# A change to a kernel

A Trainium2 kernel in Tile for eight cores. Each change is traced through the code before it is run; then its result is given, and at the end why.

## The inputs

From the reference program:

~~~python
kernel_name = 'mk_seq_postln_d1_jaxref_r4_80ed1f'
_drawn_inputs = setup_float32
def setup_float32(seed: int=0):
    np.random.seed(seed)
    _w = jnp.asarray
    def _L0_attn_setup():
        import jax, jax.numpy as jnp
        import numpy as np
        N_HEADS = 16
        WINDOW = 128
        EPS = 1e-06
        NEG_INF = -1e+30
        def _l2norm(t):
            n = jnp.sqrt(jnp.sum(t * t, axis=-1, keepdims=True))
            return t / jnp.maximum(n, EPS)
        key = jax.random.key(0)
        ks = jax.random.split(key, 5)
        B, T, D = (2, 512, 256)
        scale = 1.0 / np.sqrt(D)
        return {'x': jax.random.normal(ks[0], (B, T, D), dtype=jnp.float32), 'Wq': jax.random.normal(ks[1], (D, D), dtype=jnp.float32) * scale, 'Wk': jax.random.normal(ks[2], (D, D), dtype=jnp.float32) * scale, 'Wv': jax.random.normal(ks[3], (D, D), dtype=jnp.float32) * scale, 'Wo': jax.random.normal(ks[4], (D, D), dtype=jnp.float32) * scale}
    _L0_attn_in = _L0_attn_setup()
    def _L0_ffn_setup():
        import jax, jax.numpy as jnp
        import numpy as np
        def _binarize(w):
            alpha = jax.lax.stop_gradient(jnp.mean(jnp.abs(w), axis=1, keepdims=True))
            bw = alpha * jnp.sign(w)
            return w + jax.lax.stop_gradient(bw - w)
        key = jax.random.key(0)
        k1, k2, k3, k4, k5 = jax.random.split(key, 5)
        D, H = (256, 1024)
        x = jax.random.normal(k1, (64, 196, D), dtype=jnp.float32)
        w1 = jax.random.normal(k2, (H, D), dtype=jnp.float32) * 0.02
        b1 = jax.random.normal(k3, (H,), dtype=jnp.float32) * 0.02
        w2 = jax.random.normal(k4, (D, H), dtype=jnp.float32) * 0.02
        b2 = jax.random.normal(k5, (D,), dtype=jnp.float32) * 0.02
        return {'x': x, 'w1': w1, 'b1': b1, 'w2': w2, 'b2': b2}
    _L0_ffn_in = _L0_ffn_setup()
    _d = {'L0_attn_x': _L0_attn_in['x'], 'L0_attn_Wq': _L0_attn_in['Wq'], 'L0_attn_Wk': _L0_attn_in['Wk'], 'L0_attn_Wv': _L0_attn_in['Wv'], 'L0_attn_Wo': _L0_attn_in['Wo'], 'L0_ffn_w1': _L0_ffn_in['w1'], 'L0_ffn_b1': _L0_ffn_in['b1'], 'L0_ffn_w2': _L0_ffn_in['w2'], 'L0_ffn_b2': _L0_ffn_in['b2']}
    _x0 = _d['L0_attn_x']
    _d['L0_attn_x'] = jax.random.normal(jax.random.fold_in(jax.random.key(0), 1), (1, 4096, 256), dtype=_x0.dtype)
    del _x0
    return _d
def setup_float32(seed=0):
    import zlib
    import numpy as np
    out = dict(_drawn_inputs(seed))
    spreads = {}
    factors = {'L0_ffn_b1': 8.0, 'L0_ffn_b2': 2.923}
    for name, (base, spread) in spreads.items():
        noise = np.random.default_rng([zlib.crc32(name.encode()), seed]).standard_normal(out[name].shape)
        drawn = base * np.exp(spread * noise) if base else spread * noise
        out[name] = jnp.asarray(drawn.astype(out[name].dtype))
    for name, factor in factors.items():
        out[name] = (out[name] * factor).astype(out[name].dtype)
    return out
def setup_inputs():
    return {k: jnp.asarray(v).astype(jnp.bfloat16) for k, v in setup_float32(0).items()}
~~~

## The kernel

This version passes the check below.

~~~python
import numpy as np
import ml_dtypes
import concourse.bass as bass
from concourse import mybir
from concourse.libnrt import PhysicalAddress, get_dma_mask_from_physical, logical_to_physical_core_id
BF = mybir.dt.bfloat16
F32 = mybir.dt.float32
I32 = mybir.dt.int32
ACT = mybir.ActivationFunctionType
ALU = mybir.AluOpType
AX = mybir.AxisListType
ALL = ("core_a", "core_b", "hbm")
GROUPS = [list(range(8))]
POOL_TILES = (4, 8, 12)
def input_shard_spec():
    return {"L0_ffn_w1": (ALL, None), "L0_ffn_w2": (None, ALL)}
def _consts():
    bf = ml_dtypes.bfloat16
    p = np.arange(128)
    ident = np.eye(128, dtype=np.float32)
    blk = (p[:, None] // 16 == np.arange(32)[None, :] % 8).astype(np.float32)
    spread = [(p[:, None] - 32 * i == p[None, :] // 16).astype(np.float32) for i in range(4)]
    c1 = np.concatenate([ident, blk], 1).astype(bf)
    c2 = np.concatenate(spread, 1).astype(bf)
    base = np.linspace(0.0, 1.0, 16, dtype=np.float32)
    slopes = np.power(np.float32(2.0), -(np.float32(8.0) * base)).astype(np.float64)
    col = np.arange(128)
    m = np.zeros((128, 16, 2, 128))
    for i in range(2):
        rel = 128 * i + p[:, None] - col[None, :]
        ok = (rel >= 0) & (rel < 128)
        alibi = -slopes[None, :, None] * np.where(ok, rel, 0)[:, None, :]
        m[:, :, i, :] = np.exp(alibi) * ok[:, None, :]
    lim = np.repeat(p[:, None] // 16 == np.arange(8)[None, :], 128, axis=1).astype(bf)
    flag = np.ones((8, 128, 1), np.float32)
    flag[7] = 0
    m = m.reshape(128, 4, 4, 2, 128).transpose(0, 1, 3, 2, 4)
    return c1, c2, m.reshape(128, 16 * 256).astype(bf), lim, flag
def kernel(tc, ins, outs):
    nc = tc.nc
    x, out = ins["L0_attn_x"], outs[0]
    c1, c2, mk, lm, fl = _consts()
    c1_d = nc.inline_tensor(c1, "c_pack1")
    c2_d = nc.inline_tensor(c2, "c_pack2")
    mk_d = nc.inline_tensor(mk, "c_mask")
    lm_d = nc.inline_tensor(lm, "c_lim")
    fl_d = nc.inline_tensor(fl, "c_flag")
    pid = nc.sync.partition_id()
    xf = x.rearrange("a t d -> (a t) d")
    with (
        tc.sbuf_pool(name="sb", bufs=1) as sb,
        tc.sbuf_pool(name="wk", bufs=3) as wk,
        tc.psum_pool(name="ps", bufs=1) as ps,
    ):
        cpk = sb.tile([128, 160], BF, name="cpk")
        cpk2 = sb.tile([128, 512], BF, name="cpk2")
        msk = sb.tile([128, 16, 256], BF, name="msk")
        lim = sb.tile([128, 8, 128], BF, name="lim")
        flag = sb.tile([128, 1], F32, name="flag")
        x_sb = sb.tile([128, 5, 256], BF, name="x_sb")
        w_sb = {}
        for nm in ("Wq", "Wk", "Wv", "Wo"):
            w_sb[nm] = sb.tile([128, 2, 256], BF, name="s_" + nm)
        w1_sb = sb.tile([128, 256], BF, name="w1_sb")
        w2_sb = sb.tile([128, 2, 128], BF, name="w2_sb")
        b1_sb = sb.tile([128, 8], BF, name="b1_sb")
        b1_t = sb.tile([128, 8], F32, name="b1_t")
        b2_sb = sb.tile([128, 256], BF, name="b2_sb")
        def wld(eng, nm):
            eng.dma_start(out=w_sb[nm][:], in_=ins["L0_attn_" + nm].rearrange("(n p) d -> p n d", p=128))
        for h in range(2):
            nc.sync.dma_start(
                out=x_sb[:, h * 2 : h * 2 + 2, :],
                in_=xf[bass.ds(pid * 512 + h * 256, 256), :].rearrange("(b p) d -> p b d", p=128),
            )
        nc.scalar.dma_start(out=cpk[:], in_=c1_d[:, :])
        wld(nc.scalar, "Wk")
        wld(nc.scalar, "Wq")
        nc.gpsimd.dma_start(out=w1_sb[:], in_=ins["L0_ffn_w1"][:, :])
        nc.gpsimd.dma_start(out=w2_sb[:], in_=ins["L0_ffn_w2"].rearrange("(n p) h -> p n h", p=128))
        nc.scalar.preload_act_table_set("natural_log_exp_and_others")
        nc.sync.dma_start(out=cpk2[:], in_=c2_d[:, :])
        nc.sync.dma_start(out=x_sb[:, 4, :], in_=xf[bass.ds(((pid + 1) % 8) * 512, 128), :])
        wld(nc.sync, "Wv")
        nc.sync.dma_start(out=lim[:], in_=lm_d[:, :].rearrange("p (h c) -> p h c", h=8))
        mkv = mk_d[:, :].rearrange("p (h c) -> p h c", h=16)
        nc.sync.dma_start(out=msk[:, 0:8, :], in_=mkv[:, 0:8, :])
        nc.sync.dma_start(out=msk[:, 8:16, :], in_=mkv[:, 8:16, :])
        nc.sync.dma_start(out=flag[:], in_=fl_d[bass.ds(pid, 1), :, :].rearrange("a p o -> (a p) o"))
        wld(nc.sync, "Wo")
        nc.sync.dma_start(out=b2_sb[:], in_=ins["L0_ffn_b2"].rearrange("(o d) -> o d", o=1).to_broadcast([128, 256]))
        with nc.allow_non_contiguous_dma("bias as a column per chunk"):
            nc.sync.dma_start(out=b1_sb[:], in_=ins["L0_ffn_b1"].rearrange("(n p) -> p n", p=128))
        ident = cpk[:, 0:128]
        blk = cpk[:, 128:160]
        spread = [cpk2[:, 128 * i : 128 * i + 128] for i in range(4)]
        wrm = sb.tile([128, 512], BF, name="wrm")
        nc.vector.memset(wrm[:], 0.0)
        tiny = sb.tile([128, 1], F32, name="tiny")
        nc.vector.memset(tiny[:], 1e-19)
        eps = sb.tile([128, 1], F32, name="eps")
        nc.vector.memset(eps[:], 1e-5)
        ones = sb.tile([128, 384], BF, name="ones")
        nc.gpsimd.memset(ones[:], 1.0)
        v1 = sb.tile([128, 5, 16, 17], BF, name="v1")
        nc.gpsimd.memset(v1[:, 0:4, :, 16:17], 1.0)
        every = [sb.tile([128, 8, 256], BF, name=f"every{b}") for b in range(4)]
        y = [sb.tile([128, 256], BF, name=f"y{b}") for b in range(4)]
        manual = tc.manual_schedule(
            engines={mybir.EngineType.PE, mybir.EngineType.Activation, mybir.EngineType.DVE, mybir.EngineType.Pool}
        )
        manual.__enter__()
        def warm(n, w=512):
            pw = ps.tile([128, 512], F32, tag="w", bufs=1, name="pw")
            for _ in range(n):
                nc.tensor.matmul(pw[:, 0:w], wrm[:, 0:128], wrm[:, 0:w], start=True, stop=True)
        warm(7)
        xT = sb.tile([128, 2, 640], BF, name="xT")
        wT = {}
        def wtrans(nm, eng, tag="t", bufs=2):
            t = sb.tile([128, 2, 256], BF, name="t_" + nm)
            pt = ps.tile([128, 2, 256], BF, tag=tag, bufs=bufs, name="ptw", padded_shape=[128, 2, 512])
            for j in range(2):
                for n in range(2):
                    nc.tensor.transpose(
                        pt[:, j, n * 128 : n * 128 + 128], w_sb[nm][:, n, j * 128 : j * 128 + 128], ident
                    )
            if eng == "v":
                nc.vector.tensor_copy(t[:], pt[:])
            else:
                nc.scalar.copy(t[:], pt[:])
            wT[nm] = t
        def xtrans(b0, nb, tag="t", bufs=2):
            pt = ps.tile([128, 2, nb * 128], BF, tag=tag, bufs=bufs, name="pt", padded_shape=[128, 2, 512])
            for j in range(2):
                for b in range(nb):
                    nc.tensor.transpose(
                        pt[:, j, b * 128 : b * 128 + 128], x_sb[:, b0 + b, j * 128 : j * 128 + 128], ident
                    )
            nc.vector.tensor_copy(xT[:, :, b0 * 128 : (b0 + nb) * 128], pt[:])
        qh = sb.tile([128, 2, 8, 512], BF, name="qh")
        nc.gpsimd.memset(qh[:, 1, :, 256:512], 0.0)
        for e in every:
            nc.gpsimd.memset(e[:], 0.0)
        kh = sb.tile([128, 2, 640], BF, name="kh")
        def project(dst, nm, t0, n):
            for c in range(2):
                for j in range(2):
                    nc.tensor.matmul(
                        dst[:, c, :], wT[nm][:, j, c * 128 : c * 128 + 128], xT[:, j, t0 : t0 + n],
                        start=(j == 0), stop=(j == 1),
                    )
        def inv_norm(sqs, n, tag="t", bufs=2):
            pn = ps.tile([128, n], F32, tag=tag, bufs=bufs, name="pn", padded_shape=[128, 512])
            o = 0
            for sq in sqs:
                w = sq.shape[-1] // 4
                for i in range(4):
                    nc.tensor.matmul(
                        pn[32 * i : 32 * i + 32, o : o + w], blk, sq[:, i * w : i * w + w],
                        start=True, stop=True, tile_position=(0, 32 * i), skip_group_check=True,
                    )
                o += w
            ln = wk.tile([128, n], F32, tag="ln", name="ln")
            nc.scalar.activation(ln[:], pn[:], ACT.Ln, bias=tiny[:])
            r = wk.tile([128, n], BF, tag="r", name="r")
            nc.scalar.activation(r[:], ln[:], ACT.Exp, scale=-0.5)
            return r
        def both(ap):
            return ap.rearrange("p (c t) -> p c t", c=2)
        class Group:
            def __init__(self, t0, n):
                self.t0, self.n, self.w = t0, n, n // 2
                self.sq, self.raw, self.pp, self.pn, self.r, self.rep = {}, {}, {}, {}, {}, {}
            def proj(self, nm, pp, eng):
                self.pp[nm] = pp
                project(pp, nm, self.t0, self.n)
                sq = wk.tile([128, 2 * self.n], BF, tag="sq", name="sq", bufs=4, padded_shape=[128, 512])
                raw = wk.tile([128, 2 * self.n], BF, tag="raw", name="raw", bufs=4, padded_shape=[128, 512])
                nc.scalar.copy(both(raw[:]), pp)
                eng.tensor_tensor(sq[:], raw[:], raw[:], op=ALU.mult)
                self.sq[nm], self.raw[nm] = sq[:], raw
            def norm(self, tag, bufs, names):
                r = inv_norm([self.sq[nm] for nm in names], self.w * len(names), tag, bufs)
                for i, nm in enumerate(names):
                    self.r[nm] = r[:, i * self.w : (i + 1) * self.w]
            def expand(self, nm, rep, c):
                self.rep[nm] = rep
                for i in range(2 * c, 2 * c + 2):
                    nc.tensor.matmul(
                        rep[:, i * self.w : (i + 1) * self.w], spread[i], self.r[nm], start=True, stop=True
                    )
            def k_out(self, cs):
                for c in cs:
                    o = slice(c * self.n, (c + 1) * self.n)
                    nc.vector.scalar_tensor_tensor(
                        kh[:, c, self.t0 : self.t0 + self.n], self.rep["Wk"][:, o], 1e6, self.raw["Wk"][:, o],
                        op0=ALU.min, op1=ALU.mult,
                    )
            def q_unit(self, c, qb):
                lo = c * self.n + qb * 128 - self.t0
                qn = wk.tile([128, 128], BF, tag="qn", bufs=4, name="qn")
                nc.vector.scalar_tensor_tensor(
                    qn[:], self.rep["Wq"][:, lo : lo + 128], 1e6, self.raw["Wq"][:, lo : lo + 128],
                    op0=ALU.min, op1=ALU.mult,
                )
                return qn
            def q_move(self, q2, c):
                for h in range(8):
                    rows = slice(16 * h, 16 * h + 16)
                    nc.sync.dma_start(out=qh[rows, c, h, self.t0 : self.t0 + self.n], in_=q2[rows, :])
        def q_mask(eng, qn, c, qb, h0=0, h1=8):
            eng.tensor_tensor(
                qh[:, c, h0:h1, qb * 128 : qb * 128 + 128], qn[:].unsqueeze(1).to_broadcast([128, h1 - h0, 128]),
                lim[:, h0:h1, :], op=ALU.mult,
            )
        def bank(tag, nm, shape=(128, 2, 256), bufs=2):
            return ps.tile(list(shape), F32, tag=tag, bufs=bufs, name=nm, padded_shape=[128, 2, 256])
        def vblocks(b0, nb, tag="t", bufs=2):
            pv = ps.tile([128, nb, 256], F32, tag=tag, bufs=bufs, name="pv", padded_shape=[128, 2, 256])
            for b in range(nb):
                for j in range(2):
                    nc.tensor.matmul(
                        pv[:, b, :], xT[:, j, (b0 + b) * 128 : (b0 + b) * 128 + 128], wT["Wv"][:, j, :],
                        start=(j == 0), stop=(j == 1),
                    )
            dst, src = v1[:, b0 : b0 + nb, :, 0:16], pv[:].rearrange("p b (h d) -> p b h d", d=16)
            if b0 < 4:
                nc.scalar.copy(dst, src)
            else:
                nc.scalar.activation(dst, src, ACT.Copy, scale=flag[:])
        wsend = sb.tile([128, 512], BF, name="wsend")
        wall = sb.tile([128, 8, 512], BF, name="wall")
        asend = sb.tile([128, 2], F32, name="asend")
        aall = sb.tile([128, 8, 2], F32, name="aall")
        al1 = sb.tile([128, 1], F32, name="al1")
        dg1 = sb.tile([128, 128], BF, name="dg1")
        sg = sb.tile([128, 512], BF, name="sg")
        alb = sb.tile([128, 256], BF, name="alb")
        w2s = sb.tile([128, 8, 256], BF, name="w2s")
        def prep_a():
            nc.scalar.activation(sg[:, 0:256], w1_sb[:], ACT.Sign)
            nc.scalar.activation(sg[:, 256:512], w2_sb[:].rearrange("p n h -> p (n h)"), ACT.Sign)
        def prep_abs():
            nc.vector.tensor_reduce(al1[:], w1_sb[:], axis=AX.X, op=ALU.add, apply_absolute_value=True)
            nc.vector.tensor_scalar(dg1[:], ident, al1[:], 1.0 / 256, op0=ALU.mult, op1=ALU.mult)
            nc.vector.tensor_reduce(asend[:], w2_sb[:], axis=AX.X, op=ALU.add, apply_absolute_value=True)
        def prep_b():
            pt = ps.tile([128, 512], F32, tag="w", bufs=1, name="pw1")
            for j in range(2):
                nc.tensor.matmul(
                    pt[:, j * 128 : j * 128 + 128], sg[:, j * 128 : j * 128 + 128], dg1[:], start=True, stop=True
                )
            for j in range(2, 4):
                nc.tensor.matmul(
                    pt[:, j * 128 : j * 128 + 128], sg[:, j * 128 : j * 128 + 128], ident, start=True, stop=True
                )
            nc.scalar.copy(wsend[:], pt[:])
        def prep_send():
            with tc.collective(replica_groups=GROUPS, shared_outs=[wall[:], aall[:]], sems=1) as cc:
                (recv,) = cc.sems
                inc = cc.remote_dma_broadcast_einops(wall[:], wsend[:], remote_sem=recv, repeat="R p f -> S p R f")
                inc += cc.remote_dma_broadcast_einops(aall[:], asend[:], remote_sem=recv, repeat="R p f -> S p R f")
                cc.wait_inc(recv, inc, acquire=[wall[:], aall[:]])
        dg2 = sb.tile([128, 2, 128], BF, name="dg2")
        def recv_a():
            nc.vector.tensor_copy(b1_t[:], b1_sb[:])
            al2 = sb.tile([128, 2], F32, name="al2")
            nc.vector.tensor_reduce(al2[:], aall[:].rearrange("p r j -> p j r"), axis=AX.X, op=ALU.add)
            for j in range(2):
                nc.vector.tensor_scalar(
                    dg2[:, j, :], ident, al2[:, j : j + 1], 1.0 / 1024, op0=ALU.mult, op1=ALU.mult
                )
        def recv_b():
            pa = ps.tile([128, 256], F32, tag="t", bufs=2, name="pa", padded_shape=[128, 512])
            for j in range(2):
                nc.tensor.matmul(pa[:, j * 128 : j * 128 + 128], ones[:, 0:128], dg2[:, j, :], start=True, stop=True)
            nc.vector.tensor_copy(alb[:], pa[:])
        def recv_c(h):
            o = slice(4 * h, 4 * h + 4)
            nc.gpsimd.tensor_tensor(
                w2s[:, o, :], wall[:, o, 256:512], alb[:].unsqueeze(1).to_broadcast([128, 4, 256]), op=ALU.mult
            )
        def rsqrt(var, n=1):
            s0 = 2.0 ** (-4.0 / 9.0)
            s1 = -2.0 * s0**3
            ve = wk.tile([128, n], F32, tag="ve", name="ve")
            nc.vector.tensor_scalar(ve[:], var, 1e-5, None, op0=ALU.add)
            yv = wk.tile([128, n], I32, tag="yv", name="yv")
            nc.vector.tensor_scalar(yv[:], ve[:].bitcast(I32), -0.5, 1593766736.0, op0=ALU.mult, op1=ALU.add)
            yr = yv[:].bitcast(F32)
            for sc in (s0, s1):
                tt = wk.tile([128, n], F32, tag="tt", name="tt")
                if n == 1:
                    nc.vector.scalar_tensor_tensor(tt[:], yr, yr, ve[:], op0=ALU.mult, op1=ALU.mult)
                else:
                    nc.vector.tensor_tensor(tt[:], yr, yr, op=ALU.mult)
                    nc.vector.tensor_tensor(tt[:], tt[:], ve[:], op=ALU.mult)
                yn = wk.tile([128, n], F32, tag="yn", name="yn")
                nc.vector.scalar_tensor_tensor(yn[:], tt[:], 3.0 * sc * sc, yr, op0=ALU.subtract, op1=ALU.mult)
                yr = yn[:]
            return yr
        On = sb.tile([128, 2, 512], BF, name="On")
        x1 = sb.tile([128, 4, 256], BF, name="x1")
        x1b = sb.tile([128, 4, 256], BF, name="x1b")
        x1T = sb.tile([128, 2, 512], BF, name="x1T")
        S_tiles, P_tiles, po_tiles, on_tiles, py_tiles = {}, {}, {}, {}, {}
        ln_tiles = {}
        def scores(k):
            qb, t = divmod(k, 4)
            c = t // 2
            pS = ps.tile([128, 2, 4, 128], F32, tag="S", bufs=2, name="pS")
            S_tiles[k] = pS
            h0 = (t % 2) * 4
            for i in range(2):
                nc.tensor.matmul(
                    pS[:, i], kh[:, c, (qb + i) * 128 : (qb + i) * 128 + 128],
                    qh[:, c, h0 : h0 + 4, qb * 128 : qb * 128 + 128], start=True, stop=True,
                )
        def expo(k):
            ex = wk.tile([128, 1024], BF, tag="ex", name="ex", bufs=5)
            nc.scalar.activation(ex[:], S_tiles.pop(k)[:].rearrange("p i h q -> p (i h q)"), ACT.Exp)
            P_tiles[k] = ex
        def decay(k, eng):
            t = k % 4
            pT = wk.tile([128, 2, 4, 128], BF, tag="pT", name="pT", bufs=5)
            eng.tensor_tensor(
                pT[:].rearrange("p i h q -> p (i h q)"), P_tiles[k][:],
                msk[:, t * 4 : t * 4 + 4, :].rearrange("p h c -> p (h c)"), op=ALU.mult,
            )
            P_tiles[k] = pT
        def weighted(k):
            qb, t = divmod(k, 4)
            if qb not in po_tiles:
                po_tiles[qb] = ps.tile([128, 16, 17], F32, tag="uw"[qb % 2], bufs=1, name="po", padded_shape=[128, 16, 32])
            po, pT = po_tiles[qb], P_tiles.pop(k)
            for h4 in range(4):
                for i in range(2):
                    nc.tensor.matmul(
                        po[:, t * 4 + h4, :], pT[:, i, h4, :], v1[:, qb + i, t * 4 + h4, :],
                        start=(i == 0), stop=(i == 1),
                    )
        def post_norm(qb):
            po = po_tiles[qb]
            rz = wk.tile([128, 16], F32, tag="rz", name="rz")
            nc.vector.reciprocal(rz[:], po[:, :, 16])
            onat = wk.tile([128, 16, 16], BF, tag="on", name="onat")
            nc.vector.tensor_tensor(
                onat[:], po[:, :, 0:16], rz[:].unsqueeze(2).to_broadcast([128, 16, 16]), op=ALU.mult
            )
            on_tiles[qb] = onat
        def transposed(src, dst, qb):
            pt = ps.tile([128, 2, 128], BF, tag="t", bufs=2, name="ptt", padded_shape=[128, 2, 512])
            for j in range(2):
                nc.tensor.transpose(pt[:, j, :], src[:, j * 128 : j * 128 + 128], ident)
            nc.vector.tensor_copy(dst[:, :, qb * 128 : qb * 128 + 128], pt[:])
        def post_turn(qb):
            transposed(on_tiles[qb][:].rearrange("p h d -> p (h d)"), On, qb)
        def post_proj(qb):
            py = ps.tile([128, 256], F32, tag="t", bufs=2, name="py", padded_shape=[128, 512])
            nc.tensor.matmul(py[:], ident, x_sb[:, qb, :], start=True, stop=False)
            for c in range(2):
                nc.tensor.matmul(
                    py[:], On[:, c, qb * 128 : qb * 128 + 128], wT["Wo"][:, c, :], start=False, stop=(c == 1)
                )
            py_tiles[qb] = py
        def stats(py, mv):
            st = wk.tile([128, 6], F32, tag="st", name="st")
            nc.vector.bn_stats(st[:], py)
            nc.vector.bn_aggr(mv, st[:])
        def act_rstd(var):
            rs = wk.tile([128, 2], F32, tag="rs", name="rs")
            nc.scalar.activation(rs[:, 0:1], var, ACT.Ln, bias=eps[:])
            nc.scalar.activation(rs[:, 1:2], rs[:, 0:1], ACT.Exp, scale=-0.5)
            return rs[:, 1:2]
        def post_stats(qb, on_act):
            mv = wk.tile([128, 2], F32, tag="mv", name="mv")
            stats(py_tiles[qb][:], mv[:])
            ln_tiles[qb] = (mv, None if on_act else rsqrt(mv[:, 1:2]))
        def post_rstd(qb):
            mv = ln_tiles[qb][0]
            ln_tiles[qb] = (mv, act_rstd(mv[:, 1:2]))
        def post_x1(qb):
            mv, rstd = ln_tiles[qb]
            nc.vector.tensor_scalar(
                x1[:, qb, :], py_tiles[qb][:], mv[:, 0:1], rstd, op0=ALU.subtract, op1=ALU.mult
            )
            nc.gpsimd.tensor_tensor(x1b[:, qb, :], x1[:, qb, :], b2_sb[:], op=ALU.add)
        def post_x1T(qb):
            transposed(x1[:, qb, :], x1T, qb)
        def one(tag, bufs, nm, shape=(128, 512)):
            return ps.tile(list(shape), F32, tag=tag, bufs=bufs, name=nm, padded_shape=[128, 512])
        def half(tag, bufs, nm):
            return ps.tile([128, 2, 256], F32, tag=tag, bufs=bufs, name=nm)
        def wide(nm):
            return ps.tile([128, 2, 256], F32, tag="S", bufs=2, name=nm, padded_shape=[128, 2, 512])
        wtrans("Wk", "s")
        wtrans("Wq", "s")
        prep_abs()
        xtrans(0, 2, "u", 1)
        prep_a()
        warm(2)
        ga, gb, gh = Group(0, 256), Group(256, 256), Group(512, 128)
        ga.proj("Wk", wide("pk1")[:], nc.vector)
        ga.proj("Wq", wide("pq1")[:], nc.vector)
        wtrans("Wv", "v")
        xtrans(2, 2)
        warm(1)
        ga.norm("u", 1, ("Wk", "Wq"))
        warm(1)
        prep_b()
        rk, rq = one("t", 2, "rk1"), one("t", 2, "rq1")
        for c in range(2):
            ga.expand("Wk", rk, c)
            ga.expand("Wq", rq, c)
        vblocks(0, 2, "u", 1)
        ga.k_out([0])
        qn = {}
        qn[0, 0] = ga.q_unit(0, 0)
        q_mask(nc.vector, qn[0, 0], 0, 0, 0, 4)
        scores(0)
        q_mask(nc.vector, qn[0, 0], 0, 0, 4, 8)
        nc.gpsimd.tensor_scalar(v1[:, 4, :, 16], ones[:, 0:16], flag[:], None, op0=ALU.mult)
        late = {}
        def fill(k, fn):
            late.setdefault(k, []).append(fn)
        def gb_norm(nm):
            gb.norm("t", 2, (nm,))
        def gb_k():
            rk = one("t", 2, "rk2")
            for c in range(2):
                gb.expand("Wk", rk, c)
            gb.k_out([0, 1])
        def gb_q():
            rq = one("t", 2, "rq2")
            for c in range(2):
                gb.expand("Wq", rq, c)
            q2 = sb.tile([128, 256], BF, name="q2")
            nc.vector.scalar_tensor_tensor(
                q2[:], rq[:, 256:512], 1e6, gb.raw["Wq"][:, 256:512], op0=ALU.min, op1=ALU.mult
            )
            gb.q_move(q2, 1)
            qn[0, 2] = gb.q_unit(0, 2)
            qn[0, 3] = gb.q_unit(0, 3)
        def halo_start():
            xtrans(4, 1)
        def halo_proj():
            pkh = ps.tile([128, 2, 128], F32, tag="t", bufs=2, name="pkh", padded_shape=[128, 2, 256])
            gh.proj("Wk", pkh[:], nc.vector)
        def halo_norm():
            gh.norm("t", 2, ("Wk",))
        def halo_k():
            rk = one("t", 2, "rkh", (128, 256))
            for c in range(2):
                gh.expand("Wk", rk, c)
            gh.k_out([0, 1])
        def ga_c1():
            ga.k_out([1])
            qn[1, 0] = ga.q_unit(1, 0)
            q_mask(nc.vector, qn[1, 0], 1, 0)
        def ga_q1():
            for c in range(2):
                qn[c, 1] = ga.q_unit(c, 1)
        fill(0, ga_c1)
        fill(0, prep_send)
        fill(0, lambda: gb.proj("Wk", half("u", 1, "pk2")[:], nc.vector))
        fill(0, lambda: gb.proj("Wq", half("w", 1, "pq2")[:], nc.gpsimd))
        fill(0, ga_q1)
        fill(1, lambda: gb_norm("Wk"))
        fill(1, lambda: q_mask(nc.vector, qn[0, 1], 0, 1))
        fill(2, gb_k)
        fill(2, lambda: gb_norm("Wq"))
        fill(3, gb_q)
        fill(3, lambda: vblocks(2, 2))
        fill(3, lambda: q_mask(nc.vector, qn[1, 1], 1, 1))
        fill(5, lambda: q_mask(nc.vector, qn[0, 2], 0, 2))
        fill(4, lambda: wtrans("Wo", "v"))
        fill(6, lambda: q_mask(nc.gpsimd, qn[0, 3], 0, 3))
        fill(7, halo_start)
        fill(8, halo_proj)
        fill(9, halo_norm)
        fill(10, halo_k)
        fill(11, recv_a)
        fill(12, lambda: vblocks(4, 1))
        fill(14, recv_b)
        fill(14, lambda: (recv_c(0), recv_c(1)))
        ends = {}
        def fill_end(k, fn):
            ends.setdefault(k, []).append(fn)
        for qb in range(2):
            s0 = 4 * qb + 5
            fill(s0 + 1, lambda qb=qb: post_turn(qb))
            fill(s0 + 2, lambda qb=qb: (post_proj(qb), post_stats(qb, True)))
            fill(s0 + 3, lambda qb=qb: (post_rstd(qb), post_x1(qb)))
            fill(s0 + 4, lambda qb=qb: post_x1T(qb))
        fill(13, lambda: post_turn(2))
        fill(14, lambda: post_proj(2))
        fill(15, lambda: (post_stats(2, True), post_rstd(2)))
        of = out.rearrange("a t d -> (a t) d").rearrange("(r b p) d -> p r b d", r=8, b=4)
        class Ffn:
            def __init__(self, i, b0, nb):
                self.i, self.b0, self.nb = i, b0, nb
                self.n = nb * 128
                self.hT = sb.tile([128, 8, self.n], BF, name=f"hT{i}")
                self.mv = sb.tile([128, nb, 2], F32, name=f"mv{i}")
                self.py = {}
            def up(self, n0, per):
                ph = ps.tile(
                    [128, per, self.n], F32, tag="S", bufs=2, name="ph", padded_shape=[128, per, 1024 // per]
                )
                t0 = self.b0 * 128
                for n in range(n0, n0 + per):
                    for j in range(2):
                        nc.tensor.matmul(
                            ph[:, n - n0, :], wall[:, n, j * 128 : j * 128 + 128], x1T[:, j, t0 : t0 + self.n],
                            start=(j == 0), stop=(j == 1),
                        )
                for n in range(n0, n0 + per):
                    nc.scalar.activation(self.hT[:, n, :], ph[:, n - n0, :], ACT.Gelu, bias=b1_t[:, n : n + 1])
            def down(self, b, tag, bufs):
                py = ps.tile([128, 256], F32, tag=tag, bufs=bufs, name="py2", padded_shape=[128, 512])
                nc.tensor.matmul(py[:], ident, x1b[:, self.b0 + b, :], start=True, stop=False)
                for n in range(8):
                    nc.tensor.matmul(
                        py[:], self.hT[:, n, b * 128 : b * 128 + 128], w2s[:, n, :], start=False, stop=(n == 7)
                    )
                self.py[b] = py
            def measure(self, b):
                stats(self.py[b][:], self.mv[:, b, :])
            def finish(self, b, rstd):
                nc.vector.tensor_scalar(
                    y[self.b0 + b][:], self.py[b][:], self.mv[:, b, 0:1], rstd, op0=ALU.subtract, op1=ALU.mult
                )
        def send_to_first(cc):
            for arm in tc.SwitchCoreId([mybir.EngineType.Pool]):
                rank = arm.logical % 8
                first = arm.logical - rank
                def phys(r):
                    return logical_to_physical_core_id(first + r, arm.node_id_4)
                dst = PhysicalAddress.from_phys(phys(0), node_id=arm.node_id_4)
                for b in range(4):
                    cc.remote_dma(
                        every[b][:, rank, :], y[b][:], remote_sem=cc.sems[b], pid=dst.pnc, routing_id=dst.rid,
                        dma_engine_mask=get_dma_mask_from_physical(phys(rank), phys(0)),
                    )
                if rank == 0:
                    inc = sum(get_dma_mask_from_physical(phys(r), phys(0)).bit_count() for r in range(8))
                    for b in range(4):
                        cc.wait_inc(cc.sems[b], inc, acquire=[every[b][:]])
        fa, fc, fb = Ffn(0, 0, 2), Ffn(1, 2, 1), Ffn(2, 3, 1)
        pv_at = {}
        for k in range(16):
            pv_at.setdefault(k + (3 if k in POOL_TILES else 1), []).append(k)
        for k in range(16):
            if k < 15:
                scores(k + 1)
            expo(k)
            if k in (5, 9, 13):
                post_norm(k // 4 - 1)
            if k > 0:
                decay(k - 1, nc.gpsimd if (k - 1) in POOL_TILES else nc.vector)
            for fn in late.get(k, []):
                fn()
            if k == 15:
                nc.scalar.preload_act_table_set("gelu_and_others")
                fa.up(0, 2)
            for j in pv_at.get(k, []):
                weighted(j)
            for fn in ends.get(k, []):
                fn()
        decay(15, nc.vector)
        fa.up(2, 2)
        weighted(15)
        post_norm(3)
        fa.up(4, 2)
        post_turn(3)
        post_proj(3)
        fa.up(6, 2)
        post_x1(2)
        post_stats(3, False)
        post_x1T(2)
        post_x1(3)
        fc.up(0, 8)
        post_x1T(3)
        fa.down(0, "u", 1)
        fa.measure(0)
        fb.up(0, 8)
        nc.scalar.preload_act_table_set("natural_log_exp_and_others")
        fa.finish(0, rsqrt(fa.mv[:, 0, 1:2]))
        fa.down(1, "w", 1)
        fa.measure(1)
        fa.finish(1, act_rstd(fa.mv[:, 1, 1:2]))
        fc.down(0, "t", 2)
        fc.measure(0)
        fc.finish(0, act_rstd(fc.mv[:, 0, 1:2]))
        fb.down(0, "t", 2)
        fb.measure(0)
        fb.finish(0, act_rstd(fb.mv[:, 0, 1:2]))
        with tc.collective(replica_groups=GROUPS, shared_outs=[e[:] for e in every], sems=4) as cc:
            send_to_first(cc)
        for b in range(4):
            for r2 in range(2):
                o = slice(r2 * 4, r2 * 4 + 4)
                (nc.sync, nc.scalar)[r2].dma_start(out=of[:, o, b, :], in_=every[b][:, o, :])
        manual.__exit__(None, None, None)
~~~

## The check

Each version is built for the chip and then run in the instruction-level simulator with its race detector on. The run must end, and the outputs must be finite and agree with the reference within bounds. A version can fail by a data race, a semaphore race, a deadlock, NaN or inf, wrong values, a read of memory that it has not written, or a refusal by the build. The simulator fills memory that was never written with NaN and refuses most reads of bytes that still belong to an earlier tile. Tile gives a tile its slot at its first write; tiles of one tag take their slots in the order in which the code first writes them, while other ready work may be reordered; a deadlock over slots is found when the kernel is built. The race detector takes semaphore waits and drains, with what follows from them, as order. Queue order serves between TensorE's matmuls and transposes, except in the row-tile case below; on another engine it does not order a compute instruction's write after an earlier compute instruction's read, whatever the distance. It also counts as data races, when nothing orders them, two engines on one PSUM bank and 32-partition quadrant, reads included; two matmuls from different row tiles of one tiling mode into one bank and quadrant; and two Pool instructions in which different Q7 cores both read or both write the same 16 partitions, the cores being counted from each operand's start partition. A wait on an engine's compute instruction covers its earlier compute instructions. Most reads of SBUF or PSUM bytes last written under another tensor's name are refused, padding included.

## Change 1, to the kernel above

~~~diff
--- before.py
+++ after.py
@@ -281,23 +281,19 @@
             nc.gpsimd.tensor_tensor(
                 w2s[:, o, :], wall[:, o, 256:512], alb[:].unsqueeze(1).to_broadcast([128, 4, 256]), op=ALU.mult
             )
-        def rsqrt(var, n=1):
+        def rsqrt(var, eng):
             s0 = 2.0 ** (-4.0 / 9.0)
             s1 = -2.0 * s0**3
-            ve = wk.tile([128, n], F32, tag="ve", name="ve")
-            nc.vector.tensor_scalar(ve[:], var, 1e-5, None, op0=ALU.add)
-            yv = wk.tile([128, n], I32, tag="yv", name="yv")
-            nc.vector.tensor_scalar(yv[:], ve[:].bitcast(I32), -0.5, 1593766736.0, op0=ALU.mult, op1=ALU.add)
+            ve = wk.tile([128, 1], F32, tag="ve", name="ve")
+            eng.tensor_scalar(ve[:], var, 1e-5, None, op0=ALU.add)
+            yv = wk.tile([128, 1], I32, tag="yv", name="yv")
+            eng.tensor_scalar(yv[:], ve[:].bitcast(I32), -0.5, 1593766736.0, op0=ALU.mult, op1=ALU.add)
             yr = yv[:].bitcast(F32)
             for sc in (s0, s1):
-                tt = wk.tile([128, n], F32, tag="tt", name="tt")
-                if n == 1:
-                    nc.vector.scalar_tensor_tensor(tt[:], yr, yr, ve[:], op0=ALU.mult, op1=ALU.mult)
-                else:
-                    nc.vector.tensor_tensor(tt[:], yr, yr, op=ALU.mult)
-                    nc.vector.tensor_tensor(tt[:], tt[:], ve[:], op=ALU.mult)
-                yn = wk.tile([128, n], F32, tag="yn", name="yn")
-                nc.vector.scalar_tensor_tensor(yn[:], tt[:], 3.0 * sc * sc, yr, op0=ALU.subtract, op1=ALU.mult)
+                tt = wk.tile([128, 1], F32, tag="tt", name="tt")
+                eng.scalar_tensor_tensor(tt[:], yr, yr, ve[:], op0=ALU.mult, op1=ALU.mult)
+                yn = wk.tile([128, 1], F32, tag="yn", name="yn")
+                eng.scalar_tensor_tensor(yn[:], tt[:], 3.0 * sc * sc, yr, op0=ALU.subtract, op1=ALU.mult)
                 yr = yn[:]
             return yr
         On = sb.tile([128, 2, 512], BF, name="On")
@@ -356,8 +352,10 @@
             nc.vector.tensor_copy(dst[:, :, qb * 128 : qb * 128 + 128], pt[:])
         def post_turn(qb):
             transposed(on_tiles[qb][:].rearrange("p h d -> p (h d)"), On, qb)
-        def post_proj(qb):
+        def post_proj(qb, busy=0):
             py = ps.tile([128, 256], F32, tag="t", bufs=2, name="py", padded_shape=[128, 512])
+            for _ in range(busy):
+                nc.tensor.matmul(py[:], wrm[:, 0:128], wrm[:, 0:256], start=True, stop=True)
             nc.tensor.matmul(py[:], ident, x_sb[:, qb, :], start=True, stop=False)
             for c in range(2):
                 nc.tensor.matmul(
@@ -373,13 +371,13 @@
             nc.scalar.activation(rs[:, 0:1], var, ACT.Ln, bias=eps[:])
             nc.scalar.activation(rs[:, 1:2], rs[:, 0:1], ACT.Exp, scale=-0.5)
             return rs[:, 1:2]
-        def post_stats(qb, on_act):
+        def post_stats(qb):
             mv = wk.tile([128, 2], F32, tag="mv", name="mv")
             stats(py_tiles[qb][:], mv[:])
-            ln_tiles[qb] = (mv, None if on_act else rsqrt(mv[:, 1:2]))
-        def post_rstd(qb):
-            mv = ln_tiles[qb][0]
-            ln_tiles[qb] = (mv, act_rstd(mv[:, 1:2]))
+            ln_tiles[qb] = mv
+        def post_rstd(qb, eng=None):
+            mv = ln_tiles[qb]
+            ln_tiles[qb] = (mv, rsqrt(mv[:, 1:2], eng) if eng else act_rstd(mv[:, 1:2]))
         def post_x1(qb):
             mv, rstd = ln_tiles[qb]
             nc.vector.tensor_scalar(
@@ -480,22 +478,18 @@
         fill(8, halo_proj)
         fill(9, halo_norm)
         fill(10, halo_k)
-        fill(11, recv_a)
-        fill(12, lambda: vblocks(4, 1))
-        fill(14, recv_b)
-        fill(14, lambda: (recv_c(0), recv_c(1)))
-        ends = {}
-        def fill_end(k, fn):
-            ends.setdefault(k, []).append(fn)
+        fill(10, recv_a)
+        fill(11, lambda: vblocks(4, 1))
+        fill(12, lambda: (recv_b(), recv_c(0)))
+        fill(13, lambda: recv_c(1))
         for qb in range(2):
-            s0 = 4 * qb + 5
-            fill(s0 + 1, lambda qb=qb: post_turn(qb))
-            fill(s0 + 2, lambda qb=qb: (post_proj(qb), post_stats(qb, True)))
-            fill(s0 + 3, lambda qb=qb: (post_rstd(qb), post_x1(qb)))
-            fill(s0 + 4, lambda qb=qb: post_x1T(qb))
-        fill(13, lambda: post_turn(2))
-        fill(14, lambda: post_proj(2))
-        fill(15, lambda: (post_stats(2, True), post_rstd(2)))
+            s0 = 4 * qb + 6
+            fill(s0, lambda qb=qb: (post_norm(qb), post_turn(qb)))
+            fill(s0 + 1, lambda qb=qb: (post_proj(qb), post_stats(qb)))
+            fill(s0 + 2, lambda qb=qb: (post_rstd(qb), post_x1(qb)))
+            fill(s0 + 3, lambda qb=qb: post_x1T(qb))
+        fill(13, lambda: (post_norm(2), post_turn(2)))
+        fill(14, lambda: (post_proj(2), post_stats(2), post_rstd(2, nc.gpsimd)))
         of = out.rearrange("a t d -> (a t) d").rearrange("(r b p) d -> p r b d", r=8, b=4)
         class Ffn:
             def __init__(self, i, b0, nb):
@@ -548,15 +542,14 @@
                     for b in range(4):
                         cc.wait_inc(cc.sems[b], inc, acquire=[every[b][:]])
         fa, fc, fb = Ffn(0, 0, 2), Ffn(1, 2, 1), Ffn(2, 3, 1)
-        pv_at = {}
-        for k in range(16):
-            pv_at.setdefault(k + (3 if k in POOL_TILES else 1), []).append(k)
+        pv_at = {15: [13, 14]}
+        for k in range(13):
+            at = k + (3 if k in POOL_TILES else 2)
+            pv_at.setdefault(12 if k == 11 else at, []).append(k)
         for k in range(16):
             if k < 15:
                 scores(k + 1)
             expo(k)
-            if k in (5, 9, 13):
-                post_norm(k // 4 - 1)
             if k > 0:
                 decay(k - 1, nc.gpsimd if (k - 1) in POOL_TILES else nc.vector)
             for fn in late.get(k, []):
@@ -566,18 +559,17 @@
                 fa.up(0, 2)
             for j in pv_at.get(k, []):
                 weighted(j)
-            for fn in ends.get(k, []):
-                fn()
         decay(15, nc.vector)
         fa.up(2, 2)
         weighted(15)
         post_norm(3)
+        post_turn(3)
+        post_proj(3, 1)
+        post_x1(2)
+        post_stats(3)
+        post_rstd(3, nc.vector)
         fa.up(4, 2)
-        post_turn(3)
-        post_proj(3)
         fa.up(6, 2)
-        post_x1(2)
-        post_stats(3, False)
         post_x1T(2)
         post_x1(3)
         fc.up(0, 8)
@@ -586,14 +578,14 @@
         fa.measure(0)
         fb.up(0, 8)
         nc.scalar.preload_act_table_set("natural_log_exp_and_others")
-        fa.finish(0, rsqrt(fa.mv[:, 0, 1:2]))
+        fa.finish(0, rsqrt(fa.mv[:, 0, 1:2], nc.vector))
         fa.down(1, "w", 1)
         fa.measure(1)
+        fc.down(0, "t", 2)
         fa.finish(1, act_rstd(fa.mv[:, 1, 1:2]))
-        fc.down(0, "t", 2)
         fc.measure(0)
+        fb.down(0, "t", 2)
         fc.finish(0, act_rstd(fc.mv[:, 0, 1:2]))
-        fb.down(0, "t", 2)
         fb.measure(0)
         fb.finish(0, act_rstd(fb.mv[:, 0, 1:2]))
         with tc.collective(replica_groups=GROUPS, shared_outs=[e[:] for e in every], sems=4) as cc:
~~~

### Trace

1. The diff, in order.
   - `rsqrt(var, eng)`: tiles `ve`, `yv`, `tt`, `yn` become [128, 1]; the engine is a parameter; the `n > 1` branch goes.
   - `post_proj(qb, busy=0)`: optional zero matmuls into `py` (tag t).
   - `post_stats` stores only `mv`; `post_rstd` picks ACT or `rsqrt` on `eng`.
   - Fills: `recv_a` 11 to 10, `vblocks(4, 1)` 12 to 11, `recv_b` and `recv_c` to 12 and 13; `post_norm` moves into fills 6, 10, 13; the chain for block 2 ends at 14 with Pool arithmetic.
   - `pv_at` is rewritten (tags u and w, pT slots); `ends` goes.
   - Tail: turn, proj, x1(2), stats and rstd of block 3 come before `fa.up(4, 2)`; two `down` calls precede `finish` calls (tag t).

2. `pv_at` by hand. It starts as `{15: [13, 14]}`. The entries are 0 at 2, 1 at 3, 2 at 4, 3 at 5, 4 and 5 at 7, 6 at 8, 7 at 9, 8 and 9 at 11, 10 and 11 at 12, and 12 appended at 15, giving [13, 14, 12]. With `weighted(15)` in the tail, all sixteen occur once. `decay(k)` is issued at k+1: decay 0 at 1 before its use at 2, decay 11 at the head of 12 before its use, decay 14 at the head of 15. Every `P_tiles.pop` finds a pT tile and not an ex tile.

3. Does the order 13, 14, 12 damage accumulation? Each head has its own 17 columns, with `start=(i == 0)` and `stop=(i == 1)` back to back. The Trainium skill's PSUM page says `first_mm` clears bits over the bank and quadrants, not data. No group is open when another starts, so finished columns of `po` keep their sums in any order.

4. Does `post_norm` see all four units? Norm 0 is at fill 6, after `weighted(3)` at 5. Norm 1 is at 10, after `weighted(7)` at 9. Norm 2 is at 13, after 8 to 11 at 11 and 12. Norm 3 follows `weighted(15)`. All 272 columns of each `po` are written first.

5. Tags u and w, one buffer each. po0 (u) is first written at k=2; `pk2` on u was read by `nc.scalar.copy` at k=0. po1 (w) begins at 7, after `pq2` was copied at 0. po2 (u) begins at 11, with norm 0 at 6. po3 (w) begins at 15, with norm 1 at 10. `fa.down(0, "u", 1)` follows norm 2, and `fa.down(1, "w", 1)` follows norm 3. No first write waits on a later reader.

6. pT has five buffers. At `decay(10)` in k=11 the live ones are 8, 9, 10. At `decay(14)` in k=15 they are 12, 13, 14. Under strict rotation, `decay(13)` at k=14 reuses the slot of 8, read at k=11, and `decay(15)` reuses the slot of 10, read at 12. That closes without a cycle.

7. V data: `weighted(4)` at 7 needs blocks 1 and 2, and `vblocks(2, 2)` is at 3. `weighted(12)` needs blocks 3 and 4, and `vblocks(4, 1)` is at 11, with its xT from `halo_start` at 7. The halo K from `halo_k` at 10 precedes `scores(12)`, issued at the head of 11.

8. Tag t, two buffers, in the loop. k=7: `pt`, then py0. k=8: `pkh` beside py0, then `post_x1(0)` frees py0. k=9: `pn`, then the x1T transpose. k=10: `rkh`, then the `ptt` of turn 1. k=11: `pv`, then py1. k=12: `pa` takes the slot that ACT freed from `pv`, or under rotation the one it held; then x1(1) releases py1. k=13: two transposes. k=14: py2. At most one long-lived tile exists beside a short one, and each short one's reader is issued immediately.

9. Tag t, tail. py2 is live; `ptt` of turn 3 takes the other slot and is copied. py3 takes that one if slots are picked free. If slots rotate, py3 may wait for `post_x1(2)`. Would that be a cycle? On VectorE, x1(2) comes before `post_stats(3)` and depends on py2, `mv` and Pool's rstd only, so it can run. x1T(2) then has py2's slot, and x1T(3) follows `post_x1(3)`. `fc.down` and `fb.down` use two slots whose transposes were already copied. Issuing `fb.down` before `fc.finish` needs exactly two live tiles, which exist.

10. `busy=1`: `nc.tensor.matmul(py[:], wrm[:, 0:128], wrm[:, 0:256], start=True, stop=True)`. `wrm` was set to zero by memset. The next matmul, `ident` against `x_sb`, has `start=True` and overwrites all 256 columns. The writes share TensorE, so queue order serves and nothing leaks into py3.

11. Receive side: `recv_a` at 10 reads `aall`, acquired by `cc.wait_inc` in `prep_send` at 0. `recv_b` at 12 needs `dg2`, written at 10. `recv_c(0)` needs `alb` and is queued after it; `recv_c(1)` is at 13. `w2s` is complete before `fa.down`. `b1_t` is written at 10, before the first Gelu at 15.

12. Pool arithmetic: `post_rstd(2, nc.gpsimd)` at k=14. Operands are `mv` from VectorE, `ve`, `yv`, `tt`, `yn`, all SBUF, so the ban on PSUM for GpSimd is not touched; the PSUM reader `bn_stats` stays on VectorE. The chain is dependent on one engine, but Tile emits the waits, and all operands start at partition 0, so each core meets its own partitions. The int32 output is the fp32 product-sum converted; the Trainium skill's GPSIMD page says ordinary elementwise computes in fp32 and excepts only an all-integer `tensor_tensor` add. A rounding difference in the seed is far below bf16.

13. Is `scalar_tensor_tensor` taken on Pool? The kernel already uses Pool `tensor_scalar` and `tensor_tensor`, not this form. The Trainium skill does not say. The operands are plain [128, 1] fp32, with `yr` as pointer scalar and one immediate, so nothing printed refuses it, though some doubt stays.

14. Rings of three: `yn` for block 2 takes two slots, the second read by `post_x1(2)`. Block 3's two are written after that read in VectorE order, and `fa`'s two after `post_x1(3)`. `mv` of blocks 2 and 3 fit together. Crossings between Pool and VectorE in a slot are tracked by tile.

15. Names and tables: `post_x1` unpacks a pair, and every block gets `post_rstd` first (8, 12, 14, tail). Every `rsqrt` call passes an engine. ACT Ln/Exp for block 1 is at 12, before the Gelu load at 15; the tail's `act_rstd` calls follow the reload.

16. Weighing: no race, cycle, missing write or value fault follows from the lines. The riskiest new access is the Pool `rsqrt` chain feeding `post_x1(2)`; its all-SBUF operands and Tile's waits close it, with a residual chance of a build refusal over `eng.scalar_tensor_tensor`. The forecast is a pass.

Verdict before the run: it passes the check (chance of passing: 77 in 100).

### Result

The version was refused by the build.

~~~text
ValueError: I-711: Engine Pool is invalid for TensorScalarPtr instruction. Must be DVE. A scalar_tensor_tensor runs only on the Vector engine (DVE), and the compiler refuses the program. Use nc.vector.scalar_tensor_tensor
~~~

## Trying a fix

I-711 says that `scalar_tensor_tensor`, built as TensorScalarPtr, runs on DVE only. Step 13 suspected this form but let it pass, and step 16 kept it as a residual risk. The change made the engine of `rsqrt` a parameter, and `post_rstd(2, nc.gpsimd)` in fill 14 binds it to Pool. Each of the two Newton rounds then issues the form twice, for `tt` and for `yn`: four refused instructions, although the message shows one. The other `rsqrt` calls pass `nc.vector`, and no other printed Pool call uses the form. A repair can supply the same arithmetic in `tensor_tensor` and `tensor_scalar`, on Pool only. Moving the call to VectorE would undo the change's aim, and unfusing every call would lengthen the VectorE chains needlessly.

~~~diff
--- before.py
+++ after.py
@@ -282,5 +282,5 @@
                 w2s[:, o, :], wall[:, o, 256:512], alb[:].unsqueeze(1).to_broadcast([128, 4, 256]), op=ALU.mult
             )
-        def rsqrt(var, eng):
+        def rsqrt(var, eng, fused=True):
             s0 = 2.0 ** (-4.0 / 9.0)
             s1 = -2.0 * s0**3
@@ -292,7 +292,13 @@
             for sc in (s0, s1):
                 tt = wk.tile([128, 1], F32, tag="tt", name="tt")
-                eng.scalar_tensor_tensor(tt[:], yr, yr, ve[:], op0=ALU.mult, op1=ALU.mult)
                 yn = wk.tile([128, 1], F32, tag="yn", name="yn")
-                eng.scalar_tensor_tensor(yn[:], tt[:], 3.0 * sc * sc, yr, op0=ALU.subtract, op1=ALU.mult)
+                if fused:
+                    eng.scalar_tensor_tensor(tt[:], yr, yr, ve[:], op0=ALU.mult, op1=ALU.mult)
+                    eng.scalar_tensor_tensor(yn[:], tt[:], 3.0 * sc * sc, yr, op0=ALU.subtract, op1=ALU.mult)
+                else:
+                    eng.tensor_tensor(tt[:], yr, yr, op=ALU.mult)
+                    eng.tensor_tensor(tt[:], tt[:], ve[:], op=ALU.mult)
+                    eng.tensor_scalar(tt[:], tt[:], 3.0 * sc * sc, None, op0=ALU.subtract)
+                    eng.tensor_tensor(yn[:], tt[:], yr, op=ALU.mult)
                 yr = yn[:]
             return yr
@@ -376,7 +382,7 @@
             stats(py_tiles[qb][:], mv[:])
             ln_tiles[qb] = mv
-        def post_rstd(qb, eng=None):
+        def post_rstd(qb, eng=None, fused=True):
             mv = ln_tiles[qb]
-            ln_tiles[qb] = (mv, rsqrt(mv[:, 1:2], eng) if eng else act_rstd(mv[:, 1:2]))
+            ln_tiles[qb] = (mv, rsqrt(mv[:, 1:2], eng, fused) if eng else act_rstd(mv[:, 1:2]))
         def post_x1(qb):
             mv, rstd = ln_tiles[qb]
@@ -490,5 +496,5 @@
             fill(s0 + 3, lambda qb=qb: post_x1T(qb))
         fill(13, lambda: (post_norm(2), post_turn(2)))
-        fill(14, lambda: (post_proj(2), post_stats(2), post_rstd(2, nc.gpsimd)))
+        fill(14, lambda: (post_proj(2), post_stats(2), post_rstd(2, nc.gpsimd, False)))
         of = out.rearrange("a t d -> (a t) d").rearrange("(r b p) d -> p r b d", r=8, b=4)
         class Ffn:
~~~

Pool now gets only `tensor_tensor` and `tensor_scalar`, forms that the kernel already issues there, in the same order of arithmetic. The tile counts stay, and the in-place updates of `tt` cover identical elements from partition 0, with Tile's waits between instructions. What remains is the int32 seed of `tensor_scalar` on Pool, with two immediates and a bitcast input, which the refusal may have hidden, as it may a slot fault; neither looks likely. A pass is expected. Chance of passing: 85 in 100.

The patched version passed the check.

The run confirms that the refusal is gone and that no second fault was hidden: the Pool seed arithmetic passed too. It was not run on a chip. The patch cures the fault, and the only order that it adds lies within the longer Pool chain. `post_rstd(2, ...)` stays on Pool, at the price of four instructions per Newton round there instead of two; the VectorE calls keep the fused form. No further place needs mending.

## Why change 1 failed

The rule is the one in the build's message: the fused `scalar_tensor_tensor` belongs to the Vector engine alone, whatever its operands are. Before the change both lines of `rsqrt` named `nc.vector`, which kept every call legal; the `eng` parameter removed that protection. The patch removes the refused instructions and keeps the formula: first `yr * yr * ve`, then `(tt - 3.0 * sc * sc) * yr`.

On a chip. The build refuses this version, so no program exists and nothing reaches a chip.

The trace in hindsight. Step 13 was wrong to let the form pass. It asked the right question, "Is `scalar_tensor_tensor` taken on Pool?", noted that the kernel uses only `tensor_scalar` and `tensor_tensor` there, and concluded "nothing printed refuses it, though some doubt stays". Plain operands were taken as evidence for the opcode. The printed code gave a strong hint: each `scalar_tensor_tensor` of the passing kernel is on `nc.vector`, while its Pool arithmetic uses the other two forms. That hint proves nothing alone; the rule itself is in the build's message. Step 16 ranked this doubt as residual, although it is what the build refused, and its forecast of a pass was false.

Step 12 checked memory and partitions but not whether Pool has the instruction. The slot, tag and order steps name no further fault, and the patched version keeps the lines they rest on, apart from those inside `rsqrt`, where `tt` and `yn` keep the order of their first writes.

To carry over. When a helper's hard-coded `nc.vector` becomes an `eng` parameter and a call passes `nc.gpsimd`, check every instruction in the helper for being legal on Pool, apart from its operands; `scalar_tensor_tensor` is Vector only.
